# Layer-3 product of the last two row tiles done in plain fp32, with the end-of-kernel schedule and the last output buffer reworked

A Trainium2 kernel in raw Bass, reviewed for correctness before it was run.

## The reference

~~~python
import numpy as np
import jax
import jax.numpy as jnp
def _softmax(x, axis=-1):
    return jax.nn.softmax(x, axis=axis)
def _gelu(x):
    return jax.nn.gelu(x, approximate=True)
def _silu(x):
    return jax.nn.silu(x)
def _sigmoid(x):
    return jax.nn.sigmoid(x)
def _layernorm(x, axis=-1, eps=1e-05):
    m = jnp.mean(x, axis=axis, keepdims=True)
    v = jnp.var(x, axis=axis, keepdims=True)
    return (x - m) / jnp.sqrt(v + eps)
def _scatter_add(tgt, idx, src, axis=0):
    return tgt.at[idx].add(src)
def _segment_sum(src, seg, n):
    return jax.ops.segment_sum(src, seg, n)
kernel_name = 'mk_cond_resid_d4_seqx_r8_13f0e5'
def setup_inputs(seed: int=0):
    np.random.seed(seed)
    _w = jnp.asarray
    def _rec_inputs():
        import jax
        import jax.numpy as jnp
        _rk = jax.random.key(seed)
        x = 7.22e-05 + 1 * jax.random.normal(jax.random.fold_in(_rk, 1), (64, 32, 512), jnp.float32)
        _lenS = 32 - jax.random.randint(jax.random.fold_in(_rk, 7), (64,), 0, max(1, 32 // 4) + 1, jnp.int32)
        _lenS2 = 32 - jax.random.randint(jax.random.fold_in(_rk, 8), (64,), 0, max(1, 32 // 4) + 1, jnp.int32)
        itok_B_2_6 = jax.random.randint(jax.random.fold_in(_rk, 11), (64,), 2, 7, jnp.int32)
        itok_B_0_15 = jax.random.randint(jax.random.fold_in(_rk, 12), (64,), 0, 16, jnp.int32)
        itok_B_0_7 = jax.random.randint(jax.random.fold_in(_rk, 13), (64,), 0, 8, jnp.int32)
        return (x, itok_B_2_6, itok_B_0_15, itok_B_0_7)
    x, itok_B_2_6, itok_B_0_15, itok_B_0_7 = _rec_inputs()
    def _L0_cond_setup():
        import jax, jax.numpy as jnp
        import numpy as np
        B, N, H, F = (4, 64, 512, 1376)
        L, R, RANK = (1, 16, 16)
        SCALE = 0.5
        key = jax.random.key(seed)
        ks = jax.random.split(key, 12)
        nrm = lambda k, shape, fan: jax.random.normal(k, shape, jnp.float32) * fan ** (-0.5)
        inp = {'x': jax.random.normal(ks[0], (B, N, H), jnp.float32), 'W_gate': nrm(ks[1], (F, H), H), 'W_up': nrm(ks[2], (F, H), H), 'W_down': nrm(ks[3], (H, F), F), 'A_gate': nrm(ks[4], (L, R, RANK, H), H), 'B_gate': nrm(ks[5], (L, R, F, RANK), RANK), 'A_up': nrm(ks[6], (L, R, RANK, H), H), 'B_up': nrm(ks[7], (L, R, F, RANK), RANK), 'A_down': nrm(ks[8], (L, R, RANK, F), F), 'B_down': nrm(ks[9], (L, R, H, RANK), RANK), 'lora_indices': jax.random.randint(ks[10], (B,), 0, R), 'layer_idx': 0}
        return inp
    _L0_cond_all = _L0_cond_setup()
    _L0_cond_in = {k: v for k, v in _L0_cond_all.items() if k in ('W_gate', 'W_up', 'W_down', 'A_gate', 'B_gate', 'A_up', 'B_up', 'A_down', 'B_down')}
    del _L0_cond_all
    def _L1_cond_setup():
        import jax, jax.numpy as jnp
        import numpy as np
        B, C, T = (64, 32, 512)
        S, D = (16, 32)
        key = jax.random.key(seed)
        k1, k2, k3 = jax.random.split(key, 3)
        x = jax.random.normal(k1, (B, C, T), dtype=jnp.float32)
        condition = jax.random.randint(k2, (B,), 0, S, dtype=jnp.int64)
        bound = float(np.sqrt(6.0 / C))
        weights = jax.random.uniform(k3, (S, C, D), dtype=jnp.float32, minval=-bound, maxval=bound)
        return {'x': x, 'condition': condition, 'weights': weights}
    _L1_cond_all = _L1_cond_setup()
    _L1_cond_in = {k: v for k, v in _L1_cond_all.items() if k in ('weights',)}
    del _L1_cond_all
    def _L2_cond_setup():
        import jax, jax.numpy as jnp
        import numpy as np
        TOP_K = 2
        LANG_BIAS = 5.0
        SCALING = 32.0 / 16.0
        LANGUAGE_PAD_ID = -1
        key = jax.random.key(seed)
        ks = jax.random.split(key, 6)
        B, T, D, O, E, R = (4, 256, 512, 512, 8, 16)
        x = jax.random.normal(ks[0], (B, T, D), dtype=jnp.float32)
        language_ids = jax.random.randint(ks[1], (B,), 0, E).astype(jnp.int64)
        W = jax.random.normal(ks[2], (O, D), dtype=jnp.float32) * (1.0 / np.sqrt(D))
        Wr = jax.random.normal(ks[3], (E, D), dtype=jnp.float32) * (1.0 / np.sqrt(D))
        A = jax.random.normal(ks[4], (E, R, D), dtype=jnp.float32) * (1.0 / np.sqrt(D))
        Bm = jax.random.normal(ks[5], (O, R), dtype=jnp.float32) * 0.0
        Bm = jnp.broadcast_to(Bm, (E, O, R)) + jax.random.normal(ks[5], (E, O, R), dtype=jnp.float32) * 0.02
        return {'x': x, 'language_ids': language_ids, 'W': W, 'Wr': Wr, 'A': A, 'B': Bm}
    _L2_cond_all = _L2_cond_setup()
    _L2_cond_in = {k: v for k, v in _L2_cond_all.items() if k in ('W', 'Wr', 'A', 'B')}
    del _L2_cond_all
    def _L3_cond_setup():
        import jax, jax.numpy as jnp
        import numpy as np
        NUM_CONDITIONS = 16
        IN_CH = 32
        OUT_CH = 32
        B = 64
        T = 512
        key = jax.random.key(seed)
        k_x, k_w, k_c = jax.random.split(key, 3)
        x = jax.random.normal(k_x, (B, IN_CH, T), dtype=jnp.float32)
        bound = float(np.sqrt(6.0 / IN_CH))
        weights = jax.random.uniform(k_w, (NUM_CONDITIONS, IN_CH, OUT_CH), dtype=jnp.float32, minval=-bound, maxval=bound)
        condition = jax.random.randint(k_c, (B,), 0, NUM_CONDITIONS, dtype=jnp.int64)
        return {'x': x, 'weights': weights, 'condition': condition}
    _L3_cond_all = _L3_cond_setup()
    _L3_cond_in = {k: v for k, v in _L3_cond_all.items() if k in ('weights',)}
    del _L3_cond_all
    return {'x': x, 'itok_B_2_6': itok_B_2_6, 'itok_B_0_15': itok_B_0_15, 'itok_B_0_7': itok_B_0_7, 'L0_cond_W_gate': _L0_cond_in['W_gate'], 'L0_cond_W_up': _L0_cond_in['W_up'], 'L0_cond_W_down': _L0_cond_in['W_down'], 'L0_cond_A_gate': _L0_cond_in['A_gate'], 'L0_cond_B_gate': _L0_cond_in['B_gate'], 'L0_cond_A_up': _L0_cond_in['A_up'], 'L0_cond_B_up': _L0_cond_in['B_up'], 'L0_cond_A_down': _L0_cond_in['A_down'], 'L0_cond_B_down': _L0_cond_in['B_down'], 'L1_cond_weights': _L1_cond_in['weights'], 'L2_cond_W': _L2_cond_in['W'], 'L2_cond_Wr': _L2_cond_in['Wr'], 'L2_cond_A': _L2_cond_in['A'], 'L2_cond_B': _L2_cond_in['B'], 'L3_cond_weights': _L3_cond_in['weights']}
def reference(x, itok_B_2_6, itok_B_0_15, itok_B_0_7, L0_cond_W_gate, L0_cond_W_up, L0_cond_W_down, L0_cond_A_gate, L0_cond_B_gate, L0_cond_A_up, L0_cond_B_up, L0_cond_A_down, L0_cond_B_down, L1_cond_weights, L2_cond_W, L2_cond_Wr, L2_cond_A, L2_cond_B, L3_cond_weights):
    import jax
    import jax.numpy as jnp
    def _L0_cond_ref(x, W_gate, W_up, W_down, A_gate, B_gate, A_up, B_up, A_down, B_down, lora_indices, layer_idx):
        import jax, jax.numpy as jnp
        import numpy as np
        B, N, H, F = (4, 64, 512, 1376)
        L, R, RANK = (1, 16, 16)
        SCALE = 0.5
        def lora_add(base, inp, A, B):
            Ab = A[layer_idx][lora_indices]
            Bb = B[layer_idx][lora_indices]
            t = jnp.einsum('bri,bni->bnr', Ab, inp)
            return base + jnp.einsum('bor,bnr->bno', Bb, t) * SCALE
        gate = lora_add(jnp.einsum('bnh,fh->bnf', x, W_gate), x, A_gate, B_gate)
        up = lora_add(jnp.einsum('bnh,fh->bnf', x, W_up), x, A_up, B_up)
        act = jax.nn.silu(gate) * up
        down = lora_add(jnp.einsum('bnf,hf->bnh', act, W_down), act, A_down, B_down)
        return down
    def _L1_cond_ref(x, condition, weights):
        import jax, jax.numpy as jnp
        import numpy as np
        B, C, T = (64, 32, 512)
        S, D = (16, 32)
        W = weights[condition]
        return jnp.einsum('bct,bcd->bdt', x, W)
    def _L2_cond_ref(x, language_ids, W, Wr, A, B):
        import jax, jax.numpy as jnp
        import numpy as np
        TOP_K = 2
        LANG_BIAS = 5.0
        SCALING = 32.0 / 16.0
        LANGUAGE_PAD_ID = -1
        base = jnp.einsum('btd,od->bto', x, W)
        E = Wr.shape[0]
        logits = jnp.einsum('btd,ed->bte', x.astype(jnp.float32), Wr.astype(jnp.float32))
        expert_targets = language_ids
        valid = expert_targets >= 0
        tgt = jnp.where(valid, expert_targets, 0)
        bias = jax.nn.one_hot(tgt, E, dtype=logits.dtype) * LANG_BIAS
        bias = jnp.where(valid[:, None], bias, 0.0)
        logits = logits + bias[:, None, :]
        topw, topi = jax.lax.top_k(logits, TOP_K)
        weights = jax.nn.softmax(topw, axis=-1)
        gates = jnp.sum(jax.nn.one_hot(topi, E, dtype=weights.dtype) * weights[..., None], axis=-2)
        gates = gates.astype(x.dtype)
        h = jnp.einsum('btd,erd->bter', x, A)
        lora_out = jnp.einsum('bter,bte,eor->bto', h, gates, B)
        return base + SCALING * lora_out
    def _L3_cond_ref(x, weights, condition):
        import jax, jax.numpy as jnp
        import numpy as np
        NUM_CONDITIONS = 16
        IN_CH = 32
        OUT_CH = 32
        B = 64
        T = 512
        W = weights[condition]
        return jnp.einsum('bct,bcd->bdt', x, W)
    x = x + _L0_cond_ref(x, L0_cond_W_gate, L0_cond_W_up, L0_cond_W_down, L0_cond_A_gate, L0_cond_B_gate, L0_cond_A_up, L0_cond_B_up, L0_cond_A_down, L0_cond_B_down, itok_B_2_6, 0)
    x = x + _L1_cond_ref(x, itok_B_0_15, L1_cond_weights)
    x = x + _L2_cond_ref(x, itok_B_0_7, L2_cond_W, L2_cond_Wr, L2_cond_A, L2_cond_B)
    x = x + _L3_cond_ref(x, L3_cond_weights, itok_B_0_15)
    return x
_drawn_inputs = setup_inputs
def setup_inputs(seed=0):
    import zlib
    import numpy as np
    out = dict(_drawn_inputs(seed))
    spreads = {}
    factors = {}
    for name, (base, spread) in spreads.items():
        noise = np.random.default_rng([zlib.crc32(name.encode()), seed]).standard_normal(out[name].shape)
        drawn = base * np.exp(spread * noise) if base else spread * noise
        out[name] = jnp.asarray(drawn.astype(out[name].dtype))
    for name, factor in factors.items():
        out[name] = (out[name] * factor).astype(out[name].dtype)
    return out
~~~

## The kernel before

This version passed the check below.

Parts that the change does not touch are left out, as marked.

~~~python
from contextlib import ExitStack
import numpy as np
import concourse.bass as bass
from concourse import mybir
F32 = mybir.dt.float32
F32R = mybir.dt.float32r
I32 = mybir.dt.int32
U32 = mybir.dt.uint32
ALU = mybir.AluOpType
ACT = mybir.ActivationFunctionType
AX_X = mybir.AxisListType.X
P = 128
BATCHES, CH, H = 64, 32, 512
F = 1376
RANK = 16
ADAPTERS = 16
CONDS = 16
EXPERTS = 8
LORA_SCALE = 0.5
LANG_BIAS = 5.0
SCALING = 2.0
ROWS = BATCHES * CH
HC = H // P
NT = ROWS // P
TB = P // CH
TR = TB * RANK
FC = -(-F // P)
CHUNKS = [(1024, F), (0, 512), (512, 1024)]
NC = len(CHUNKS)
STEPS = NT * NC
AW = 2 * TR
GATE0 = CHUNKS[0][1] - CHUNKS[0][0]
GATE0_PITCH = AW + GATE0 + AW
HALF = H // 2
AD_HALF = TR // 2
D_COLS = HALF + AD_HALF
A_GU = HC * 2 * RANK
A_WORDS = A_GU + FC * RANK
W13_FIRST = 8
WARM_UP = 10
BD = 8
H_HALF = EXPERTS * RANK // 2
# ... lines 43 to 50 left out
CONST_COLS = {}
# ... lines 52 to 59 left out
        "row": p[:, None],
        "iota": np.broadcast_to(np.arange(EXPERTS), (P, EXPERTS)),
        "ident": np.eye(P),
    }
    at = 0
    for name, b in blocks.items():
        CONST_COLS[name] = (at, at + b.shape[1])
        at += b.shape[1]
    return np.concatenate([b.astype(np.float32) for b in blocks.values()], axis=1)
CONSTS = const_array()
ORDER = [(0, 0), (0, 1), (1, 0), (0, 2), (1, 1), (1, 2)] + [(i, n) for i in range(2, NT) for n in range(NC)]
FREE = 6
def step_of(i, n):
    return ORDER.index((i, n))
def slot(s):
    return (0, 1, 2, 0, 1, 0)[s] if s < FREE else (s + 1) % 2
def slot_before(s):
    return max((k for k in range(s) if slot(k) == slot(s)), default=None)
def down_no(s):
    i, n = ORDER[s]
    return i * NC + n
def gu_done(i):
    return step_of(i, NC - 1) + 1
def x_pieces(i):
    return [(0, HC // 2), (HC // 2, HC)] if i == 0 else [(0, HC)]
def wgu_items(n, m):
    return [("wgu", n, m, c) for c in range(HC)]
# ... lines 87 to 91 left out
def plain_loads(s):
# ... lines 93 to 97 left out
    i, n = ORDER[s]
    return [("x", i + 1, 0)] if n == 0 and 2 <= i < NT - 1 else []
def a_items(i):
    return [("a", i, b) for b in range(TB)]
# ... lines 102 to 121 left out
def lane_jobs(s):
    if s <= FREE:
        w1u = wgu_items(1, 1)
        return {-1: first_items(),
# ... lines 126 to 131 left out
                4: [("gate", 4), ("bd", 0)] + wd_items(2) + [("act", 2), ("b", 5), ("x", 2, 0)],
                5: [("tdm", 0), ("td", 0), ("act", 3), ("x1", 0), ("at", 2), ("gate", 5), ("b", 6)],
                6: [("act", 4), ("tm", 2), ("act", 5), ("t", 2), ("adt", 2), ("bd", 1), ("tdm", 1), ("gate", 6),
                    ("b", 7)]}[s]
# ... lines 136 to 158 left out
NO_SPLIT = ("gate", "tm", "tdm", "x1")
def bass_conditioned_residual_chain(nc, x_t, x_rows, it_lora, it_cond, it_lang, wgu, wd, a_all, b_d,
                                    w13, w2ra_t, b2, consts, *rest):
    b_gu, (out,) = rest[:NC], rest[NC:]
    splits = [j for s in range(-1, STEPS + 1) for j in lane_jobs(s) if j[0] not in NO_SPLIT]
    split_no = {j: n + 1 for n, j in enumerate(splits)}
    with ExitStack() as ctx:
        def sb(name, shape, dt=F32, stack=ctx):
            return stack.enter_context(nc.sbuf_tensor(name, [P, *shape], dt))
        def ps(name, shape, stack=ctx):
            return stack.enter_context(nc.psum_tensor(name, [P, *shape], F32))
        def sb_raw(name, shape, stack=ctx):
            with nc.sbuf_tensor(name + "_raw", [P, *shape], F32) as raw:
                pass
            return sb(name, shape, F32R, stack), raw
        def sem(name):
            return ctx.enter_context(nc.semaphore(name))
# ... lines 176 to 182 left out
        x_scratch = nc.dram_tensor("x_after_l0", [ROWS, H], F32, kind="Internal").ap()
        bd_scratch = nc.dram_tensor("bd13", [NT, P, 4 * P], F32, kind="Internal").ap()
# ... lines 185 to 187 left out
        ident = const("ident")
        mem_a = ExitStack()
        a_raw = sb("a_raw", [TB, A_WORDS], F32, mem_a)
        xt0, xt0_raw = sb_raw("xt0", [2, HC, P], mem_a)
        wg0_sb, wg0_raw = sb_raw("wg0_sb", [2, HC, GATE0_PITCH], mem_a)
        wu0_sb, wu0_raw = sb_raw("wu0_sb", [2, HC, GATE0], mem_a)
        w1_sb, w1_raw = sb_raw("w1_sb", [2, 2, HC, width(1)], mem_a)
        w2_sb, w2_raw = sb_raw("w2_sb", [2, 2, HC, width(2)], mem_a)
        xt1, xt1_raw = sb_raw("xt1", [2, HC, P], mem_a)
        xt, xt_raw = (xt0, xt1), (xt0_raw, xt1_raw)
        wd_sb, wd_raw = sb_raw("wd_sb", [FC, 2, 2, AD_HALF + HALF + AD_HALF], mem_a)
        act = sb("act", [2, H], F32, mem_a)
        with nc.sbuf_tensor("a_raw1", [P, TB, A_WORDS], F32) as a_raw1:
            pass
        act_hl = sb("act_hl", [2, 2, HC, P], F32R, mem_a)
        b_sel, b_raw = sb_raw("b_sel", [2, 2, 2 * H], mem_a)
        t_m = sb("t_m", [2, 2, TR], F32, mem_a)
        t_hl = sb("t_hl", [2, 2, P], F32R, mem_a)
        picked = t_m[:, 0, 0, :]
        td = sb("td", [2, TR], F32, mem_a)
        td_hl = sb("td_hl", [P], F32R, mem_a)
        bd_hl, bd_hl_raw = sb_raw("bd_hl", [2, H], mem_a)
        x_res = sb("x_res", [2, H], F32, mem_a)
        w13_raw = sb("w13_raw", [2, 2 * CH], F32, mem_a)
        bd_raw = sb("bd_raw", [2, P], F32, mem_a)
        bd_hl13 = sb("bd_hl13", [2, 2, P], F32R, mem_a)
        mem_a.close()
        banks_a = ExitStack()
        gu_ps = {i: [ps(f"gu_ps{i}_{m}", [H], banks_a) for m in range(2)] for i in (1, 0)}
        down_ps = ps("down_ps", [2, H], banks_a)
        act_t = ps("act_t", [HC, P], banks_a)
        t_ps = ps("t_ps", [HC, P], banks_a)
        banks_a.close()
        x1 = sb("x1", [2, H])
        route = sb("route", [2, 64])
        w2ra_hl, w2ra_raw = sb_raw("w2ra_hl", [2, HC, L2_COLS])
        x2 = sb("x2", [3, H])
        lang5 = sb("lang5", [NT, EXPERTS])
        order = sb("order", [2, EXPERTS], U32)
        bd13_hl = sb("bd13_hl", [BD, 2, 2, P], F32R)
        x1_hl = sb("x1_hl", [2, 2, H], F32R)
        b2_hl, b2_raw = sb_raw("b2_hl", [2, H])
        hg = sb("hg", [2, P])
        hgt_hl = sb("hgt_hl", [2, 2, P], F32R)
        x2t_hl = sb("x2t_hl", [2, 2, HC, P], F32R)
        x3 = sb("x3", [3, H])
        x3_hl = sb("x3_hl", [2, 2, H], F32R)
        y = sb("y", [2, H])
        l1_ps = ps("l1_ps", [H])
        x2t_ps = ps("x2t_ps", [HC, P])
        l2_ps = [ps(f"l2_ps{i}", [2, H]) for i in range(2)]
        hgt_ps = ps("hgt_ps", [H])
        l3_ps = ps("l3_ps", [H])
        def pieces(t):
            return [(0, H)] if t < NT - 1 else [(0, HALF), (HALF, H)]
        def l3_of(t, n):
            a, b = pieces(t)[n]
            return (l3_ps if t < NT - 1 else (l1_ps, hgt_ps)[n])[:, a:b]
        def halves(v, a, b):
            return v[:, a:b].rearrange("p (j n) -> p j n", n=HALF)
        def base_of(t, a, b):
            return l2_ps[t % 2][:, a // HALF:b // HALF, 0:HALF]
        def logits_of(t):
            at = L2_WIDTH[0]
            return l2_ps[t % 2][:, 1, at:at + EXPERTS]
        def h_of(t):
            return l2_ps[t % 2][:, :, HALF:HALF + H_HALF].rearrange("p j (e r) -> p j e r", r=RANK)
        s_const = sem("s_const")
        s_ident = sem("s_ident")
        s_const2 = sem("s_const2")
        s_warm = sem("s_warm")
# ... lines 259 to 286 left out
        s_bdout = sem("s_bdout")
        s_bdin = [sem(f"s_bdin{i}") for i in range(BD)]
        s_x1in = [sem(f"s_x1in{i}") for i in range(2)]
        s_whi = sem("s_whi")
        s_wlo = sem("s_wlo")
        s_lang = sem("s_lang")
        s_bd = sem("s_bd")
        s_bdhi = sem("s_bdhi")
        s_bdlo = sem("s_bdlo")
        s_x1hi = sem("s_x1hi")
        s_x1lo = sem("s_x1lo")
# ... lines 298 to 409 left out
        def _(sp):
# ... lines 411 to 429 left out
            def load_tile(t):
                sp.wait_ge(s_xout[t % 2], 16 * (t // 2 + 1))
                if t >= 2:
                    sp.wait_ge(s_x2, t - 1)
                sp.dma_start(x1[:, t % 2, :], x_scratch[t * P:(t + 1) * P, :]).then_inc(s_x1in[t % 2], 16)
            def store_bd(t):
                sp.wait_ge(s_bdlo, t + 1)
                sp.dma_start(bd_scratch[t, :, :], bd_hl13[:].bitcast(F32).rearrange("p a m n -> p (a m n)")).then_inc(s_bdout, 16)
            def load_bd(t):
                sp.wait_ge(s_bdout, 16 * (t + 1))
                if t >= BD:
                    sp.wait_ge(s_l3, t - BD + 1)
                sp.dma_start(bd13_hl[:, t % BD, :, :, :].bitcast(F32).rearrange("p a m n -> p (a m n)"),
                             bd_scratch[t, :, :]).then_inc(s_bdin[t % BD], 16)
            early = CONST_COLS["ident"][0]
            for s in range(-1, STEPS):
# ... lines 446 to 468 left out
                if s == STEPS - 1:
                    sp.wait_ge(s_gu, chunk_done(1))
                    sp.dma_start(w2_parts(HC)[0], b2).then_inc(s_w[HC], 16)
                    for t in range(3, BD):
                        load_bd(t)
                if s == 4:
# ... lines 475 to 486 left out
            load_tile(2)
            load_tile(3)
            store_tile(NT - 1)
            for t in range(4, NT + 5):
                if t < NT:
                    load_tile(t)
                if BD <= t < NT:
                    load_bd(t)
                if t >= 5:
                    u = t - 5
                    for n, (a, b) in enumerate(pieces(u)):
                        sp.wait_ge(s_y, u + n + 1)
                        sp.dma_start(out[u * P:(u + 1) * P, a:b], y[:, u % 2, a:b]).then_inc(s_out[u % 2], 16)
            for i in range(2):
                sp.wait_ge(s_out[i], 16 * sum(len(pieces(t)) for t in range(i, NT, 2)))
        @block.gpsimd
        def _(pool):
            def gather(dst, table, idx, s):
                nc.gpsimd.indirect_dma_start(
                    out=dst, out_offset=None, in_=table,
                    in_offset=bass.IndirectOffsetOnAxis(ap=idx, axis=0)).then_inc(s, 16)
            def gather_item(it):
                kind = it[0]
                if kind == "a":
                    _, i, b = it
                    if b == 0 and i == 0:
                        pool.wait_ge(s_idx, IDX_BATCH)
                    elif b == 0 and i >= 2:
                        pool.wait_ge(s_lo, s_lo_of(("adt", 0 if i == 2 else i - 1)))
                    at = i * TB + b
                    dst, landed = (a_raw1, s_a1_in) if i == 1 else (a_raw, s_a_in)
                    gather(dst[:, b, :], a_all, idx_batch[:, at:at + 1], landed)
                elif kind == "b":
                    s = it[1]
                    if s == 0:
                        pool.wait_ge(s_idx, IDX_RANK)
                    if s >= 2:
                        pool.wait_ge(s_gu, s - 1)
                    i, n = ORDER[s]
                    gather(parts(it)[0], b_gu[n], idx_rank[:, i:i + 1], landing(it)[0])
                elif kind == "bd":
                    i = it[1]
                    if i >= 1:
                        pool.wait_ge(s_dl, i)
                    gather(parts(it)[0], b_d, idx_rank[:, i:i + 1], landing(it)[0])
                else:
                    t = it[1]
                    if t == 0:
                        pool.wait_ge(s_idx, N_IDX)
                    if t >= 2:
                        pool.wait_ge(s_bd, t - 1)
                    gather(w13_raw[:, t % 2, :], w13, idx_ch[:, t:t + 1], s_w13[t % 2])
            def block_diagonals(t):
                pool.wait_ge(s_w13[t % 2], 16 * (t // 2 + 1))
                if t >= 1:
                    pool.wait_ge(s_bdlo, t)
                for m in range(2):
                    ins = pool.tensor_tensor(
                        bd_raw[:, m, :].rearrange("p (b d) -> p b d", b=TB),
                        w13_raw[:, t % 2, m * CH:(m + 1) * CH].unsqueeze(1).to_broadcast([P, TB, CH]),
                        const("is_ch").unsqueeze(2).to_broadcast([P, TB, CH]), ALU.mult)
                ins.then_inc(s_bd, 1)
            def low_bd(t):
                pool.wait_ge(s_bdhi, t + 1)
                pool.tensor_tensor(bd_hl13[:, 1, :, :], bd_raw[:], bd_hl13[:, 0, :, :].bitcast(F32),
                                   ALU.subtract).then_inc(s_bdlo, 1)
            def low_x1(t):
                pool.wait_ge(s_x1hi, t + 1)
                pool.tensor_tensor(x1_hl[:, t % 2, 1, :], x1[:, t % 2, :],
                                   x1_hl[:, t % 2, 0, :].bitcast(F32), ALU.subtract).then_inc(s_x1lo, 1)
            def low_x3(t):
                pool.wait_ge(s_x3hi, t + 1)
                pool.tensor_tensor(x3_hl[:, t % 2, 1, :], x3[:, t % 3, :],
                                   x3_hl[:, t % 2, 0, :].bitcast(F32), ALU.subtract).then_inc(s_x3lo, 1)
            for s in range(-1, STEPS):
                for job in gathers(s):
                    gather_item(job)
                t = s - W13_FIRST - 2
                if 0 <= t < NT:
                    low_bd(t)
                if 0 <= t + 1 < NT:
                    block_diagonals(t + 1)
                if s == STEPS - 1:
                    low_x1(0)
                    low_x1(1)
            low_x1(2)
            for t in range(3, NT + 4):
                if 4 <= t < NT + 3:
                    low_x3(t - 4)
                if t < NT:
                    low_x1(t)
        @block.scalar
        def _(sc):
            sc.dma_start(itok[:, 0, :], it_lora.partition_broadcast(P)).then_inc(s_const, 16)
            sc.wait_ge(s_warm, 1)
            sc.activation(warm[:], warm[:], ACT.Silu)
            def hi(out_, in_):
                sc.copy(out_, in_).then_inc(s_hi, 1)
            def hi_all(operands):
                for raw, h, _ in operands:
                    ins = sc.copy(h, raw)
                ins.then_inc(s_hi, 1)
            def job_hi(job):
                kind = job[0]
                if kind in ("x1", "tm", "tdm"):
                    return
                if kind == "gate":
# ... lines 594 to 598 left out
                elif kind == "act":
# ... lines 600 to 605 left out
                    for k, j0, j1 in act_blocks(d):
                        ins = sc.copy(act_hl[0:k, d % 2, 0, j0:j1, :], act_t[0:k, j0:j1, :])
                    ins.then_inc(s_hi, 1)
                elif kind == "at":
                    if job[1] == 1:
                        sc.wait_ge(s_a1_in, 16 * TB)
                    else:
                        sc.wait_ge(s_a_in, 16 * TB * max(job[1], 1))
                    hi_all(a_of(job))
# ... lines 615 to 625 left out
                elif kind == "td":
# ... lines 627 to 630 left out
                    hi(td_hl[:], t_ps[:, 2, :])
                else:
                    landed, value = landing(job)
                    sc.wait_ge(landed, value)
                    raw, h, _ = parts(job)
                    hi(h, raw)
            def high_x2t(t):
                sc.wait_ge(s_x2t, t + 1)
                if t >= 2:
                    sc.wait_ge(s_base, t - 1)
                sc.copy(x2t_hl[:, t % 2, 0, :, :], x2t_ps[:]).then_inc(s_x2thi, 1)
            def high_hgt(t):
                sc.wait_ge(s_hgt, t + 1)
                if t >= 2:
                    sc.wait_ge(s_l2, t - 1)
                sc.copy(hgt_hl[:, t % 2, 0, :], hgt_ps[:, 0:P]).then_inc(s_hgthi, 1)
            def high_x3(t):
                if t >= 2:
                    sc.wait_ge(s_l3, t - 1)
                for n, (a, b) in enumerate(pieces(t)):
                    sc.wait_ge(s_x3, t + n + 1)
                    sc.copy(x3_hl[:, t % 2, 0, a:b], x3[:, t % 3, a:b]).then_inc(s_x3hi, 1)
            def exponential(t):
                sc.wait_ge(s_gap, t + 1)
                sc.activation(route[:, t % 2, 17:18], route[:, t % 2, 16:17], ACT.Exp, scale=-1.0).then_inc(s_exp, 1)
            def high_bd(t):
                sc.wait_ge(s_bd, t + 1)
                if t >= 1:
                    sc.wait_ge(s_bdout, 16 * t)
                sc.copy(bd_hl13[:, 0, :, :], bd_raw[:]).then_inc(s_bdhi, 1)
            def high_x1(t):
                if t == 0:
                    sc.wait_ge(s_gu, chunk_done(1))
                sc.wait_ge(s_x1in[t % 2], 16 * (t // 2 + 1))
                if t >= 2:
                    sc.wait_ge(s_l1, t - 1)
                sc.copy(x1_hl[:, t % 2, 0, :], x1[:, t % 2, :]).then_inc(s_x1hi, 1)
            def high_w2(n):
                sc.wait_ge(s_w[n], 16)
                raw, h, _ = w2_parts(n)
                sc.copy(h, raw).then_inc(s_whi, 1)
            for s in range(-1, STEPS + 1):
                for job in lane_jobs(s):
# ... lines 674 to 689 left out
                    high_x2t(0)
            for i in range(NT + 1):
                if i >= 1:
                    high_hgt(i - 1)
                    if i + 1 < NT:
                        high_x2t(i + 1)
                if 1 <= i < NT:
                    exponential(i)
                if 1 <= i < NT - 1:
                    high_x3(i - 1)
                if i + 3 < NT:
                    high_x1(i + 3)
            high_x3(NT - 2)
            high_x3(NT - 1)
        @block.vector
        def _(ve):
            sub = [0]
            def step(ins):
                sub[0] += 1
                ins.then_inc(s_idx, 1)
                ve.wait_ge(s_idx, sub[0])
            def pick(n, mask, k):
                t = BATCHES // k
                step(ve.tensor_tensor(picked.rearrange("p (t k) -> p t k", k=k),
                                      itok[:, n, :].rearrange("p (t k) -> p t k", k=k),
                                      const(mask).unsqueeze(1).to_broadcast([P, t, k]), ALU.mult))
                step(ve.tensor_reduce(sel[:, n, 0:t], picked.rearrange("p (t k) -> p t k", k=k), AX_X, ALU.add))
            def batch_indices():
                ve.wait_ge(s_const, 32)
                step(ve.tensor_scalar(idx_batch[:], itok[:, 0, :], float(P), const("row"), ALU.mult, ALU.add))
                assert sub[0] == IDX_BATCH
            def rank_indices():
                pick(0, "is_rank", TB)
                step(ve.tensor_scalar(idx_rank[:], sel[:, 0, :], float(RANK), const("row_rank"),
                                      ALU.mult, ALU.add))
                assert sub[0] == IDX_RANK
            def tile_indices():
                ve.wait_ge(s_const2, 32)
                pick(1, "is_ch", TB)
                step(ve.tensor_scalar(idx_ch[:], sel[:, 1, :], float(CH), const("row_ch"), ALU.mult, ALU.add))
                pick(2, "is_ch", TB)
                assert sub[0] == N_IDX
            def lo(out_, raw, high):
                return ve.tensor_tensor(out_, raw, high.bitcast(F32), ALU.subtract)
            def mask_t(i):
                ve.wait_ge(s_tx, i + 1)
# ... lines 736 to 755 left out
            def job_lo(job):
# ... lines 757 to 760 left out
                if kind == "tdm":
                    mask_td(job[1])
                    return
                if kind == "x1":
                    i = job[1]
                    ve.wait_ge(s_xin[i % 2], 16 * (i // 2 + 1))
                    ve.wait_ge(s_dl, i + 1)
                    x_i = x_res[:, i % 2, :].rearrange("p (j n) -> p j n", n=HALF)
                    ve.tensor_tensor(x_i, x_i, base_cols(i), ALU.add).then_inc(s_x1, 1)
                    return
                if kind == "gate":
# ... lines 772 to 787 left out
                elif kind == "td":
                    ins = lo(td_hl[TR:, :], t_ps[TR:, 2, :], td_hl[TR:, :])
                else:
                    raw, h, l = parts(job)
                    ins = lo(l, raw, h)
                ins.then_inc(s_lo, 1)
            def add_x2(t):
                ve.wait_ge(s_l1, t + 1)
                if t >= 3:
                    ve.wait_ge(s_x3, t - 2)
                ve.tensor_tensor(x2[:, t % 3, :], x1[:, t % 2, :], l1_ps[:], ALU.add).then_inc(s_x2, 1)
            def low_x2t(t):
                ve.wait_ge(s_x2thi, t + 1)
                ve.tensor_tensor(x2t_hl[:, t % 2, 1, :, :], x2t_ps[:], x2t_hl[:, t % 2, 0, :, :].bitcast(F32),
                                 ALU.subtract).then_inc(s_x2tlo, 1)
            chain = [0]
            def link(ins):
# ... lines 805 to 807 left out
            def routing_parts(t):
                r = route[:, t % 2, :]
                return (r[:, 0:8], r[:, 8:16], r[:, 16:17], r[:, 17:18], r[:, 18:19], r[:, 19:20], r[:, 20:21],
                        r[:, 24:32], r[:, 32:40], r[:, 40:48])
            def route_top(t):
                logits, top, gap, _, _, _, _, ids, _, _ = routing_parts(t)
                ve.wait_ge(s_logits, t + 1)
                if t == 0:
                    ve.wait_ge(s_lang, 2)
                link(ve.tensor_tensor(logits, logits_of(t), lang5[:, t, :], ALU.add))
                link(ve.max(top, logits))
                ve.tensor_tensor(gap, top[:, 0:1], top[:, 1:2], ALU.subtract).then_inc(s_gap, 1)
                link(ve.max_index(order[:, t % 2, :], top, logits))
                link(ve.tensor_copy(ids, order[:, t % 2, :]))
            def route_weights(t):
                _, _, _, e, e1, w0, w1, _, _, _ = routing_parts(t)
                ve.wait_ge(s_exp, t + 1)
                link(ve.tensor_scalar(e1, e, 1.0, 1.0 / SCALING, ALU.add, ALU.mult))
                link(ve.reciprocal(w0, e1))
                link(ve.tensor_tensor(w1, w0, e, ALU.mult))
            def route_gates(t):
                _, _, _, _, _, w0, w1, ids, g0, g1 = routing_parts(t)
                ve.tensor_scalar(g0, const("iota"), ids[:, 0:1], w0, ALU.is_equal, ALU.mult)
                link(ve.tensor_scalar(g1, const("iota"), ids[:, 1:2], w1, ALU.is_equal, ALU.mult))
                link(ve.tensor_tensor(g0, g0, g1, ALU.add))
                if t >= 2:
                    ve.wait_ge(s_hgt, t - 1)
                ve.wait_ge(s_base, t + 1)
                ve.tensor_tensor(hg[:, t % 2, :].rearrange("p (j e r) -> p j e r", j=2, r=RANK), h_of(t),
                                 g0.rearrange("p (j e) -> p j e", j=2).unsqueeze(3).to_broadcast(
                                     [P, 2, EXPERTS // 2, RANK]), ALU.mult).then_inc(s_hg, 1)
            def low_hgt(t):
                ve.wait_ge(s_hgthi, t + 1)
                ve.tensor_tensor(hgt_hl[:, t % 2, 1, :], hgt_ps[:, 0:P], hgt_hl[:, t % 2, 0, :].bitcast(F32),
                                 ALU.subtract).then_inc(s_hgtlo, 1)
            def add_x3(t):
                if t >= 3:
                    ve.wait_ge(s_y, t - 2)
                for n, (a, b) in enumerate(pieces(t)):
                    ve.wait_ge(s_l2, t + n + 1)
                    ve.tensor_tensor(halves(x3[:, t % 3, :], a, b), halves(x2[:, t % 3, :], a, b), base_of(t, a, b),
                                     ALU.add).then_inc(s_x3, 1)
            def low_last_x3():
                t = NT - 1
                for n, (a, b) in enumerate(pieces(t)):
                    ve.wait_ge(s_x3hi, t + n + 1)
                    ve.wait_ge(s_x3lo, t + n)
                    ve.tensor_tensor(x3_hl[:, t % 2, 1, a:b], x3[:, t % 3, a:b],
                                     x3_hl[:, t % 2, 0, a:b].bitcast(F32), ALU.subtract).then_inc(s_x3lo, 1)
            def add_y(t):
                if t >= 2:
                    ve.wait_ge(s_out[t % 2], 16 * (t // 2))
                for n, (a, b) in enumerate(pieces(t)):
                    ve.wait_ge(s_l3, t + n + 1)
                    ve.tensor_tensor(y[:, t % 2, a:b], x3[:, t % 3, a:b], l3_of(t, n),
                                     ALU.add).then_inc(s_y, 1)
            ve.memset(t_hl[:].bitcast(F32), 0.0).then_inc(s_zero, 1)
            ve.memset(warm[:], 0.0).then_inc(s_warm, 1)
            batch_indices()
            def low_w2(n):
                ve.wait_ge(s_whi, n + 1)
                raw, h, l = w2_parts(n)
                lo(l, raw, h).then_inc(s_wlo, 1)
            for s in range(-1, STEPS + 1):
                for job in lane_jobs(s):
                    if job == ("wgu", 0, 0, 2):
                        rank_indices()
                    if job == ("gate", STEPS - 1):
# ... lines 876 to 879 left out
                        ve.tensor_scalar(lang5[:], lang5[:], LANG_BIAS, None, ALU.mult).then_inc(s_lang, 1)
                        add_x2(0)
                    if job == ("tdm", NT - 1):
                        route_top(0)
                        add_x2(1)
                        low_w2(HC)
                        route_weights(0)
                    job_lo(job)
                    if job == ("td", NT - 1):
                        low_x2t(1)
                    if job == ("x1", NT - 1):
                        route_gates(0)
                        add_x2(2)
                if s == 4:
                    tile_indices()
                if s == STEPS - 2:
                    for n in range(HC):
                        low_w2(n)
                if s == STEPS - 1:
                    low_x2t(0)
            for i in range(1, NT - 1):
                low_hgt(i - 1)
                route_top(i)
                low_x2t(i + 1)
                route_weights(i)
                add_x3(i - 1)
                route_gates(i)
                if i + 2 < NT:
                    add_x2(i + 2)
                if i >= 2:
                    add_y(i - 2)
            route_top(NT - 1)
            low_hgt(NT - 2)
            route_weights(NT - 1)
            route_gates(NT - 1)
            add_x3(NT - 2)
            low_hgt(NT - 1)
            add_y(NT - 3)
            add_x3(NT - 1)
            low_last_x3()
            add_y(NT - 2)
            add_y(NT - 1)
        @block.tensor
        def _(pe):
            def product(out_, stationary, moving, start, stop):
                pe.matmul(out_, stationary[0], moving[0], start=start, stop=False, skip_group_check=True)
                pe.matmul(out_, stationary[0], moving[1], start=False, stop=False, skip_group_check=True)
                return pe.matmul(out_, stationary[1], moving[0], start=False, stop=stop, skip_group_check=True)
            def stacked(out_, stationary, moving):
                pe.matmul(out_, stationary, moving[0], start=False, stop=False, skip_group_check=True)
                return pe.matmul(out_, stationary, moving[1], start=False, stop=True, skip_group_check=True)
            def x_of(i, c):
                return xt[i % 2][:, 0, c, :], xt[i % 2][:, 1, c, :]
# ... lines 933 to 937 left out
            def gate(s, c0, c1):
                i, n = ORDER[s]
                out_ = gate_of(s) if n or i < 2 else bank(s, 0)[:, 0:AW + GATE0]
                if c0 == 0 and slot_before(s) is not None:
                    pe.wait_ge(s_mul, slot_before(s) + 1)
# ... lines 943 to 1010 left out
            def down_adapters(i):
                pe.wait_ge(s_lo, max(s_lo_of(("td", i)), s_lo_of(("bd", i))))
                for half in range(2):
                    cols = slice(half * HALF, (half + 1) * HALF)
                    mm = stacked(base_cols(i)[:, half, :], td_hl[:], [bd_hl[:, part, cols] for part in range(2)])
                mm.then_inc(s_dl, 1)
            def mix(bank, t, m, x_hl):
                return product(bank, (bd13_hl[:, t % BD, 0, m, :], bd13_hl[:, t % BD, 1, m, :]),
                               (x_hl[:, t % 2, 0, :], x_hl[:, t % 2, 1, :]), True, True)
            def l1(t):
                pe.wait_ge(s_x1lo, t + 1)
                pe.wait_ge(s_bdin[t % BD], 16 * (t // BD + 1))
                if t == 0:
                    pe.wait_ge(s_mul, STEPS - 1)
                else:
                    pe.wait_ge(s_x2, t)
                mix(l1_ps[:], t, 0, x1_hl).then_inc(s_l1, 1)
            def transpose_x2(t):
                pe.wait_ge(s_x2, t + 1)
# ... lines 1030 to 1033 left out
                mm.then_inc(s_x2t, 1)
            def l2_base(t, half, c0=0, c1=HC):
                if half == 1:
                    pe.wait_ge(s_x2tlo, t + 1)
# ... lines 1038 to 1041 left out
                    if t >= 2:
                        pe.wait_ge(s_x3, t - 1)
                        pe.wait_ge(s_hg, t - 1)
                for c in range(c0, c1):
# ... lines 1046 to 1058 left out
            def experts(t):
# ... lines 1060 to 1062 left out
                for half in range(2):
                    cols = slice(half * HALF, (half + 1) * HALF)
                    mm = product(l2_ps[t % 2][:, half, 0:HALF], (hgt_hl[:, t % 2, 0, :], hgt_hl[:, t % 2, 1, :]),
                                 (b2_hl[:, 0, cols], b2_hl[:, 1, cols]), False, True)
                    if half == 1 or len(pieces(t)) == 2:
                        mm.then_inc(s_l2, 1)
            def l3(t):
                if t == NT - 1:
                    pe.wait_ge(s_x2, NT)
                    pe.wait_ge(s_hgtlo, NT)
                elif t >= 1:
                    pe.wait_ge(s_y, t)
                for n, (a, b) in enumerate(pieces(t)):
                    pe.wait_ge(s_x3lo, t + n + 1)
                    mix(l3_of(t, n), t, 1, x3_hl[:, :, :, a:b]).then_inc(s_l3, 1)
            def whole(part, s):
                part(s, 0, HC)
            pe.wait_ge(s_zero, 1)
            for k in range(WARM_UP):
                pe.matmul(act_t[:], t_hl[:, 0, 0, :], t_hl[:], start=True, stop=True, skip_group_check=True)
            whole(gate, 0)
            whole(up, 0)
            whole(gate, 2)
            whole(up, 2)
            gate(1, 0, HC // 2)
            x_a(0)
            gate(1, HC // 2, HC)
# ... lines 1090 to 1127 left out
            for s in range(FREE + 1, STEPS):
# ... lines 1129 to 1140 left out
                if n == 0:
                    transpose_t(i)
                else:
                    adapters(s)
                if s == STEPS - 1:
# ... lines 1146 to 1149 left out
            transpose_act(STEPS - 1)
            l2_base(0, 1)
            l1(1)
            down(STEPS - 1)
            transpose_x2(1)
            l2_base(0, 0, 0, 1)
            transpose_td(NT - 1)
            l2_base(0, 0, 1, HC - 1)
            down_adapters(NT - 1)
            l2_base(0, 0, HC - 1, HC)
            l1(2)
            for i in range(1, NT - 2):
                l2_base(i, 1)
                transpose_hg(i - 1)
                transpose_x2(i + 1)
                l2_base(i, 0)
                experts(i - 1)
                if i >= 2:
                    l3(i - 2)
                l1(i + 2)
            l2_base(NT - 2, 1)
            transpose_hg(NT - 3)
            transpose_x2(NT - 1)
            l2_base(NT - 2, 0, 0, HC // 2)
            experts(NT - 3)
            l2_base(NT - 2, 0, HC // 2, HC)
            l3(NT - 4)
            l2_base(NT - 1, 1)
            transpose_hg(NT - 2)
            l2_base(NT - 1, 0)
            experts(NT - 2)
            transpose_hg(NT - 1)
            l3(NT - 3)
            experts(NT - 1)
            l3(NT - 2)
            l3(NT - 1)
IDX_BATCH = 1
IDX_RANK = IDX_BATCH + 3
N_IDX = IDX_RANK + 3 + 2
CHUNKS_AT = [sum(width(k) for k in range(n)) for n in range(NC)]
def act_blocks(s):
    ks = [cw(f) for f in pieces_of(s % NC)]
    full = sum(k == P for k in ks)
    return [(P, 0, full)] + [(k, full, full + 1) for k in ks[full:]]
def kernel(**inputs):
# ... lines 1195 to 1222 left out
    }
    for n, (c0, c1) in enumerate(CHUNKS):
        arrays[f"b_gu{n}"] = np.concatenate([m[:, c0:c1] for m in (b_gate, b_up)], axis=1)
    arrays = {k: np.ascontiguousarray(v) for k, v in arrays.items()}
    nc = bacc.Bacc("TRN2", target_bir_lowering=False, num_devices=1)
    args = [nc.dram_tensor(k, v.shape, mybir.dt.from_np(v.dtype), kind="ExternalInput").ap()
            for k, v in arrays.items()]
    args.append(nc.dram_tensor("out", (ROWS, H), F32, kind="ExternalOutput").ap())
# ... lines 1231 to 1234 left out
~~~

## The change

The tail of the kernel is a serial chain, and for the last two row tiles the high/low float32r split of `x3` lies on it. The change computes the layer-3 product of tiles 14 and 15 with one fp32 matmul that reads `x3` directly, so their high and low copies disappear. The unsplit fp32 weights travel through the existing block-diagonal scratch path in the slot that held the high part. The last tile writes its result into the free `x1` slot instead of waiting for a `y` slot, and the last trips of the vector and tensor programs are reordered to shorten the tail.

~~~diff
--- before.py
+++ after.py
@@ -68,8 +68,9 @@
     return np.concatenate([b.astype(np.float32) for b in blocks.values()], axis=1)
 CONSTS = const_array()
 ORDER = [(0, 0), (0, 1), (1, 0), (0, 2), (1, 1), (1, 2)] + [(i, n) for i in range(2, NT) for n in range(NC)]
 FREE = 6
+PLAIN = NT - 2
 def step_of(i, n):
     return ORDER.index((i, n))
 def slot(s):
     return (0, 1, 2, 0, 1, 0)[s] if s < FREE else (s + 1) % 2
@@ -209,9 +210,9 @@
         bd_hl, bd_hl_raw = sb_raw("bd_hl", [2, H], mem_a)
         x_res = sb("x_res", [2, H], F32, mem_a)
         w13_raw = sb("w13_raw", [2, 2 * CH], F32, mem_a)
         bd_raw = sb("bd_raw", [2, P], F32, mem_a)
-        bd_hl13 = sb("bd_hl13", [2, 2, P], F32R, mem_a)
+        bd_hl13, bd_plain = sb_raw("bd_hl13", [2, 2, P], mem_a)
         mem_a.close()
         banks_a = ExitStack()
         gu_ps = {i: [ps(f"gu_ps{i}_{m}", [H], banks_a) for m in range(2)] for i in (1, 0)}
         down_ps = ps("down_ps", [2, H], banks_a)
@@ -223,9 +224,9 @@
         w2ra_hl, w2ra_raw = sb_raw("w2ra_hl", [2, HC, L2_COLS])
         x2 = sb("x2", [3, H])
         lang5 = sb("lang5", [NT, EXPERTS])
         order = sb("order", [2, EXPERTS], U32)
-        bd13_hl = sb("bd13_hl", [BD, 2, 2, P], F32R)
+        bd13_hl, bd13_plain = sb_raw("bd13_hl", [BD, 2, 2, P])
         x1_hl = sb("x1_hl", [2, 2, H], F32R)
         b2_hl, b2_raw = sb_raw("b2_hl", [2, H])
         hg = sb("hg", [2, P])
         hgt_hl = sb("hgt_hl", [2, 2, P], F32R)
@@ -242,8 +243,10 @@
             return [(0, H)] if t < NT - 1 else [(0, HALF), (HALF, H)]
         def l3_of(t, n):
             a, b = pieces(t)[n]
             return (l3_ps if t < NT - 1 else (l1_ps, hgt_ps)[n])[:, a:b]
+        def y_of(t):
+            return y[:, t % 2, :] if t < NT - 1 else x1[:, t % 2, :]
         def halves(v, a, b):
             return v[:, a:b].rearrange("p (j n) -> p j n", n=HALF)
         def base_of(t, a, b):
             return l2_ps[t % 2][:, a // HALF:b // HALF, 0:HALF]
@@ -495,9 +498,9 @@
                 if t >= 5:
                     u = t - 5
                     for n, (a, b) in enumerate(pieces(u)):
                         sp.wait_ge(s_y, u + n + 1)
-                        sp.dma_start(out[u * P:(u + 1) * P, a:b], y[:, u % 2, a:b]).then_inc(s_out[u % 2], 16)
+                        sp.dma_start(out[u * P:(u + 1) * P, a:b], y_of(u)[:, a:b]).then_inc(s_out[u % 2], 16)
             for i in range(2):
                 sp.wait_ge(s_out[i], 16 * sum(len(pieces(t)) for t in range(i, NT, 2)))
         @block.gpsimd
         def _(pool):
@@ -547,10 +550,11 @@
                         const("is_ch").unsqueeze(2).to_broadcast([P, TB, CH]), ALU.mult)
                 ins.then_inc(s_bd, 1)
             def low_bd(t):
                 pool.wait_ge(s_bdhi, t + 1)
-                pool.tensor_tensor(bd_hl13[:, 1, :, :], bd_raw[:], bd_hl13[:, 0, :, :].bitcast(F32),
-                                   ALU.subtract).then_inc(s_bdlo, 1)
+                split = slice(0, 2 if t < PLAIN else 1)
+                pool.tensor_tensor(bd_hl13[:, 1, split, :], bd_raw[:, split, :],
+                                   bd_hl13[:, 0, split, :].bitcast(F32), ALU.subtract).then_inc(s_bdlo, 1)
             def low_x1(t):
                 pool.wait_ge(s_x1hi, t + 1)
                 pool.tensor_tensor(x1_hl[:, t % 2, 1, :], x1[:, t % 2, :],
                                    x1_hl[:, t % 2, 0, :].bitcast(F32), ALU.subtract).then_inc(s_x1lo, 1)
@@ -569,10 +573,10 @@
                 if s == STEPS - 1:
                     low_x1(0)
                     low_x1(1)
             low_x1(2)
-            for t in range(3, NT + 4):
-                if 4 <= t < NT + 3:
+            for t in range(3, PLAIN + 4):
+                if t >= 4:
                     low_x3(t - 4)
                 if t < NT:
                     low_x1(t)
         @block.scalar
@@ -646,19 +650,22 @@
                 sc.copy(hgt_hl[:, t % 2, 0, :], hgt_ps[:, 0:P]).then_inc(s_hgthi, 1)
             def high_x3(t):
                 if t >= 2:
                     sc.wait_ge(s_l3, t - 1)
-                for n, (a, b) in enumerate(pieces(t)):
-                    sc.wait_ge(s_x3, t + n + 1)
-                    sc.copy(x3_hl[:, t % 2, 0, a:b], x3[:, t % 3, a:b]).then_inc(s_x3hi, 1)
+                sc.wait_ge(s_x3, t + 1)
+                sc.copy(x3_hl[:, t % 2, 0, :], x3[:, t % 3, :]).then_inc(s_x3hi, 1)
             def exponential(t):
                 sc.wait_ge(s_gap, t + 1)
                 sc.activation(route[:, t % 2, 17:18], route[:, t % 2, 16:17], ACT.Exp, scale=-1.0).then_inc(s_exp, 1)
             def high_bd(t):
                 sc.wait_ge(s_bd, t + 1)
                 if t >= 1:
                     sc.wait_ge(s_bdout, 16 * t)
-                sc.copy(bd_hl13[:, 0, :, :], bd_raw[:]).then_inc(s_bdhi, 1)
+                if t < PLAIN:
+                    sc.copy(bd_hl13[:, 0, :, :], bd_raw[:]).then_inc(s_bdhi, 1)
+                else:
+                    sc.copy(bd_hl13[:, 0, 0, :], bd_raw[:, 0, :])
+                    sc.copy(bd_plain[:, 0, 1, :], bd_raw[:, 1, :]).then_inc(s_bdhi, 1)
             def high_x1(t):
                 if t == 0:
                     sc.wait_ge(s_gu, chunk_done(1))
                 sc.wait_ge(s_x1in[t % 2], 16 * (t // 2 + 1))
@@ -698,10 +705,8 @@
                 if 1 <= i < NT - 1:
                     high_x3(i - 1)
                 if i + 3 < NT:
                     high_x1(i + 3)
-            high_x3(NT - 2)
-            high_x3(NT - 1)
         @block.vector
         def _(ve):
             sub = [0]
             def step(ins):
@@ -846,22 +851,14 @@
                 for n, (a, b) in enumerate(pieces(t)):
                     ve.wait_ge(s_l2, t + n + 1)
                     ve.tensor_tensor(halves(x3[:, t % 3, :], a, b), halves(x2[:, t % 3, :], a, b), base_of(t, a, b),
                                      ALU.add).then_inc(s_x3, 1)
-            def low_last_x3():
-                t = NT - 1
-                for n, (a, b) in enumerate(pieces(t)):
-                    ve.wait_ge(s_x3hi, t + n + 1)
-                    ve.wait_ge(s_x3lo, t + n)
-                    ve.tensor_tensor(x3_hl[:, t % 2, 1, a:b], x3[:, t % 3, a:b],
-                                     x3_hl[:, t % 2, 0, a:b].bitcast(F32), ALU.subtract).then_inc(s_x3lo, 1)
             def add_y(t):
-                if t >= 2:
+                if 2 <= t < NT - 1:
                     ve.wait_ge(s_out[t % 2], 16 * (t // 2))
                 for n, (a, b) in enumerate(pieces(t)):
                     ve.wait_ge(s_l3, t + n + 1)
-                    ve.tensor_tensor(y[:, t % 2, a:b], x3[:, t % 3, a:b], l3_of(t, n),
-                                     ALU.add).then_inc(s_y, 1)
+                    ve.tensor_tensor(y_of(t)[:, a:b], x3[:, t % 3, a:b], l3_of(t, n), ALU.add).then_inc(s_y, 1)
             ve.memset(t_hl[:].bitcast(F32), 0.0).then_inc(s_zero, 1)
             ve.memset(warm[:], 0.0).then_inc(s_warm, 1)
             batch_indices()
             def low_w2(n):
@@ -896,28 +893,33 @@
                     for n in range(HC):
                         low_w2(n)
                 if s == STEPS - 1:
                     low_x2t(0)
-            for i in range(1, NT - 1):
+            for i in range(1, NT - 2):
                 low_hgt(i - 1)
                 route_top(i)
                 low_x2t(i + 1)
                 route_weights(i)
                 add_x3(i - 1)
                 route_gates(i)
-                if i + 2 < NT:
-                    add_x2(i + 2)
+                add_x2(i + 2)
                 if i >= 2:
                     add_y(i - 2)
+            low_hgt(NT - 3)
+            route_top(NT - 2)
+            add_x3(NT - 3)
+            low_x2t(NT - 1)
+            route_weights(NT - 2)
+            route_gates(NT - 2)
             route_top(NT - 1)
             low_hgt(NT - 2)
+            add_y(NT - 4)
             route_weights(NT - 1)
             route_gates(NT - 1)
             add_x3(NT - 2)
             low_hgt(NT - 1)
             add_y(NT - 3)
             add_x3(NT - 1)
-            low_last_x3()
             add_y(NT - 2)
             add_y(NT - 1)
         @block.tensor
         def _(pe):
@@ -1071,11 +1073,16 @@
                     pe.wait_ge(s_x2, NT)
                     pe.wait_ge(s_hgtlo, NT)
                 elif t >= 1:
                     pe.wait_ge(s_y, t)
+                if t < PLAIN:
+                    pe.wait_ge(s_x3lo, t + 1)
+                    mix(l3_of(t, 0), t, 1, x3_hl).then_inc(s_l3, 1)
+                    return
                 for n, (a, b) in enumerate(pieces(t)):
-                    pe.wait_ge(s_x3lo, t + n + 1)
-                    mix(l3_of(t, n), t, 1, x3_hl[:, :, :, a:b]).then_inc(s_l3, 1)
+                    pe.wait_ge(s_x3, t + n + 1)
+                    pe.matmul(l3_of(t, n), bd13_plain[:, t % BD, 0, 1, :], x3[:, t % 3, a:b],
+                              start=True, stop=True, skip_group_check=True).then_inc(s_l3, 1)
             def whole(part, s):
                 part(s, 0, HC)
             pe.wait_ge(s_zero, 1)
             for k in range(WARM_UP):
@@ -1169,14 +1176,14 @@
                 l1(i + 2)
             l2_base(NT - 2, 1)
             transpose_hg(NT - 3)
             transpose_x2(NT - 1)
-            l2_base(NT - 2, 0, 0, HC // 2)
+            l2_base(NT - 2, 0, 0, 1)
             experts(NT - 3)
-            l2_base(NT - 2, 0, HC // 2, HC)
-            l3(NT - 4)
+            l2_base(NT - 2, 0, 1, HC)
             l2_base(NT - 1, 1)
             transpose_hg(NT - 2)
+            l3(NT - 4)
             l2_base(NT - 1, 0)
             experts(NT - 2)
             transpose_hg(NT - 1)
             l3(NT - 3)
~~~

## The check

The check is the build for the chip, then a run in the instruction-level simulator with its race detector on. The run must end, and the outputs must be finite and agree with the reference within bounds. The ways it can end:

A. it passes
B. a data race: two accesses to the same memory (SBUF, PSUM or DRAM) that nothing orders, a PSUM bank conflict among them
C. a semaphore race: a wait that different increments can meet, or an increment or clear that is not ordered with a wait and can change what the wait sees
D. deadlock or hang: instructions wait on each other for ever, whether the build finds the cycle, the simulator stops, or the run times out
E. NaN or inf turns up in an output or on the way
F. wrong values: finite, but they differ from the reference by more than the check allows
G. a read of memory that was never written or still holds another tile's data, or an access out of bounds
H. the build refuses the kernel: no space, an operand or instruction that the hardware rules do not allow, or a check of the builder such as low-precision accumulation
I. the chip stops the program with an error

## The review, before the run

`NT` is 16 and `PLAIN` is 14, so tiles 0 to 13 keep the split and tiles 14 and 15 take the fp32 path.

**Split counts.** ACT runs `high_x3(i - 1)` for i = 1..14, which covers tiles 0..13. Pool runs `low_x3(t - 4)` for t = 4..17, also 0..13. `s_x3lo` ends at 14, and the largest wait on it is `t + 1` = 14 in `l3(13)`. Pool is now its only incrementer.

**Weights, tiles 14 and 15.**
- `high_bd` waits `s_bdout >= 16*t`, so the previous store has finished reading `bd_hl13`.
- Its two copies share one increment, on the second. `hi_all` already uses this form.
- `bd_plain` aliases block (0,1). `low_bd` narrows to m = 0, and block (1,1) keeps tile 13's low part, which is initialised and unused.
- `store_bd` waits `s_bdlo`, which follows both engines.
- `block_diagonals(t+1)` rewrites `bd_raw` only after `s_bdlo`, hence after both ACT reads.
- `l3` reads `bd13_plain[:, t % BD, 0, 1, :]`, which matches the `p (a m n)` layout.
- `l3` has no `s_bdin` wait, but `l1(14)` and `l1(15)` wait `s_bdin[6]` and `s_bdin[7]` for 32 earlier on the same engine.

**x3 read directly.** `s_x3` reaches 15 after tile 14, then 16 and 17 for tile 15's pieces. The waits `t + n + 1` are 15, 16 and 17. Slots 2 and 0 have no later writer.

**x1 as last output.** `add_y(15)` overwrites `x1` slot 1.
- Its readers are `high_x1(15)`, `low_x1(15)` and `add_x2(15)`.
- They chain through `s_x1hi`, `s_x1lo`, `s_l1` and `s_x2`. `l3(15)` waits `s_x2 >= 16`, and `add_y(15)` waits `s_l3`.
- There is no tile 17 load. The two output pieces are disjoint columns.

**s_out.** Dropping tile 15's wait is correct, because tile 13 still owns `y` slot 1. Tile 13's and tile 15's stores may overlap, but the only later wait on `s_out[1]` is the total, 16*9 = 144. `add_y(13)` waits 96, which only tiles 1 to 11 can supply.

**PSUM.**
- `l3(14)` uses `l3_ps` after `s_y >= 14`.
- `l3(15)` uses `l1_ps` and `hgt_ps` after `s_x2` and `s_hgtlo` reach 16.
- `l2_base(15,1)` reuses `l2_ps[1]` after `s_x3 >= 14` and `s_hg >= 14`.
- `experts(13)`, now after one chunk of `l2_base(14,0)`, writes the other `l2_ps` pair.

**Deadlock in the new order.**
- Vector's `add_x3(13)` needs `experts(13)`, which needs `low_hgt(13)`. That is earlier on vector.
- `low_x2t(15)` needs `transpose_x2(15)`, which PE issues before `experts(13)`.
- `l2_base(15,1)` needs `add_x3(13)` and `low_x2t(15)`; both precede anything on vector that needs it.
- `transpose_hg(14)` needs `route_gates(14)`. The delayed `l3(12)` follows it, and `add_y(12)` comes after `low_hgt(14)`.
- `l3(13)` waits `s_y >= 13`, met by `add_y(12)`. `low_hgt(15)` precedes `add_y(13)`, so `experts(15)` can run.
- `l3(14)` waits `s_y >= 14`, met by `add_y(13)`.
- `high_x3(13)` needs only `l3(11)` and `add_x3(13)`. No cycle appears.

**Shapes and numerics.** The matmul takes [128,128] by [128,512] or [128,256], both operands F32, with output of at most one bank and `start=True`. It drops the three-product float32r approximation, so accuracy should not fall.

**Least trust.** The aliased handles deserve the least trust. `bd_plain` is written but never read by that name, and `bd13_plain` is read but never written by that name. Correctness rests on `sb_raw` giving the same address and on tools that follow addresses. Existing raw/high pairs already rely on the shared address, and the allocation is immediate.

Chances: A 0.88, B 0.03, C 0.01, D 0.02, E 0.01, F 0.01, G 0.02, H 0.02, I 0.00.

Forecast: A.

## The result

The version read memory that it had not written, or went out of bounds.

~~~text
RuntimeError: Attempt to read data for sbuf tensor bd_hl13 (id: 43) accessed memory that's potentially conflicting with
  - bd_hl13_raw (line 172, 
~~~

## The repair

A later version passed the same check. Against the failing version:

~~~diff
--- before.py
+++ after.py
@@ -205,33 +205,33 @@
         t_m = sb("t_m", [2, 2, TR], F32, mem_a)
         t_hl = sb("t_hl", [2, 2, P], F32R, mem_a)
         picked = t_m[:, 0, 0, :]
         td = sb("td", [2, TR], F32, mem_a)
         td_hl = sb("td_hl", [P], F32R, mem_a)
         bd_hl, bd_hl_raw = sb_raw("bd_hl", [2, H], mem_a)
         x_res = sb("x_res", [2, H], F32, mem_a)
         w13_raw = sb("w13_raw", [2, 2 * CH], F32, mem_a)
         bd_raw = sb("bd_raw", [2, P], F32, mem_a)
-        bd_hl13, bd_plain = sb_raw("bd_hl13", [2, 2, P], mem_a)
+        bd_hl13 = sb("bd_hl13", [2, 2, P], F32R, mem_a)
         mem_a.close()
         banks_a = ExitStack()
         gu_ps = {i: [ps(f"gu_ps{i}_{m}", [H], banks_a) for m in range(2)] for i in (1, 0)}
         down_ps = ps("down_ps", [2, H], banks_a)
         act_t = ps("act_t", [HC, P], banks_a)
         t_ps = ps("t_ps", [HC, P], banks_a)
         banks_a.close()
         x1 = sb("x1", [2, H])
         route = sb("route", [2, 64])
         w2ra_hl, w2ra_raw = sb_raw("w2ra_hl", [2, HC, L2_COLS])
         x2 = sb("x2", [3, H])
         lang5 = sb("lang5", [NT, EXPERTS])
         order = sb("order", [2, EXPERTS], U32)
-        bd13_hl, bd13_plain = sb_raw("bd13_hl", [BD, 2, 2, P])
+        bd13_hl = sb("bd13_hl", [BD, 2, 2, P], F32R)
         x1_hl = sb("x1_hl", [2, 2, H], F32R)
         b2_hl, b2_raw = sb_raw("b2_hl", [2, H])
         hg = sb("hg", [2, P])
         hgt_hl = sb("hgt_hl", [2, 2, P], F32R)
         x2t_hl = sb("x2t_hl", [2, 2, HC, P], F32R)
         x3 = sb("x3", [3, H])
         x3_hl = sb("x3_hl", [2, 2, H], F32R)
         y = sb("y", [2, H])
         l1_ps = ps("l1_ps", [H])
@@ -658,19 +658,19 @@
                 sc.activation(route[:, t % 2, 17:18], route[:, t % 2, 16:17], ACT.Exp, scale=-1.0).then_inc(s_exp, 1)
             def high_bd(t):
                 sc.wait_ge(s_bd, t + 1)
                 if t >= 1:
                     sc.wait_ge(s_bdout, 16 * t)
                 if t < PLAIN:
                     sc.copy(bd_hl13[:, 0, :, :], bd_raw[:]).then_inc(s_bdhi, 1)
                 else:
                     sc.copy(bd_hl13[:, 0, 0, :], bd_raw[:, 0, :])
-                    sc.copy(bd_plain[:, 0, 1, :], bd_raw[:, 1, :]).then_inc(s_bdhi, 1)
+                    sc.copy(bd_hl13[:, 0, 1, :].bitcast(F32), bd_raw[:, 1, :]).then_inc(s_bdhi, 1)
             def high_x1(t):
                 if t == 0:
                     sc.wait_ge(s_gu, chunk_done(1))
                 sc.wait_ge(s_x1in[t % 2], 16 * (t // 2 + 1))
                 if t >= 2:
                     sc.wait_ge(s_l1, t - 1)
                 sc.copy(x1_hl[:, t % 2, 0, :], x1[:, t % 2, :]).then_inc(s_x1hi, 1)
             def high_w2(n):
                 sc.wait_ge(s_w[n], 16)
@@ -1074,19 +1074,19 @@
                     pe.wait_ge(s_hgtlo, NT)
                 elif t >= 1:
                     pe.wait_ge(s_y, t)
                 if t < PLAIN:
                     pe.wait_ge(s_x3lo, t + 1)
                     mix(l3_of(t, 0), t, 1, x3_hl).then_inc(s_l3, 1)
                     return
                 for n, (a, b) in enumerate(pieces(t)):
                     pe.wait_ge(s_x3, t + n + 1)
-                    pe.matmul(l3_of(t, n), bd13_plain[:, t % BD, 0, 1, :], x3[:, t % 3, a:b],
+                    pe.matmul(l3_of(t, n), bd13_hl[:, t % BD, 0, 1, :].bitcast(F32), x3[:, t % 3, a:b],
                               start=True, stop=True, skip_group_check=True).then_inc(s_l3, 1)
             def whole(part, s):
                 part(s, 0, HC)
             pe.wait_ge(s_zero, 1)
             for k in range(WARM_UP):
                 pe.matmul(act_t[:], t_hl[:, 0, 0, :], t_hl[:], start=True, stop=True, skip_group_check=True)
             whole(gate, 0)
             whole(up, 0)
             whole(gate, 2)
~~~

## Which parts matter

Each of these was run through the same check:

- only the part of the repair at lines 667 to 667 (from `sc.copy(bd_plain[:, 0, 1, :], bd_raw[:, 1, :]).then_inc(s_bdhi, 1)`) of the failing version: read memory that it had not written, or went out of bounds ("RuntimeError: Attempt to read data for sbuf tensor bd13_hl_raw (id: 51) accessed memory that's potentially conflicting with /   - bd13_hl (line 168, ")
- only the part of the repair at lines 1083 to 1083 (from `pe.matmul(l3_of(t, n), bd13_plain[:, t % BD, 0, 1, :], x3[:, t % 3, a:`) of the failing version: read memory that it had not written, or went out of bounds, as before
- the repair without its part at lines 214 to 214 (from `bd_hl13, bd_plain = sb_raw("bd_hl13", [2, 2, P], mem_a)`) of the failing version: passed the check
- the repair without its part at lines 228 to 228 (from `bd13_hl, bd13_plain = sb_raw("bd13_hl", [BD, 2, 2, P])`) of the failing version: passed the check

## Why

`sb_raw` makes two handles over one piece of SBUF. It allocates `name + "_raw"`, frees it at once, and allocates `name` in its place. The change began to write such memory through one handle and read it through the other, in two places. The simulator can refuse a read of bytes that still belong to another tensor, and it then judges by handle, not by address alone.

**First place, `bd_hl13`.** `NT` is 2048 / 128 = 16, so `PLAIN` is 14. For tiles 0 to 13 every printed write of the buffer goes through `bd_hl13`. At tile 14 `high_bd` takes its new branch:

- `sc.copy(bd_hl13[:, 0, 0, :], bd_raw[:, 0, :])` writes block (0,0) through `bd_hl13`.
- `sc.copy(bd_plain[:, 0, 1, :], bd_raw[:, 1, :])` writes block (0,1) through `bd_hl13_raw`.
- Of this buffer, `low_bd` reads only `bd_hl13[:, 0, split, :]` with `split` being `slice(0, 1)`, so it does not touch block (0,1).
- `store_bd` reads the whole buffer as `bd_hl13[:].bitcast(F32)`. Block (0,1) now belongs to `bd_hl13_raw`.

That fits the message: a read for `bd_hl13` conflicting with `bd_hl13_raw (line 172`. Counting lines, 172 is `with nc.sbuf_tensor(name + "_raw", ...)` in `sb_raw`, so the tool names where the other handle was made. It does not name the reading instruction. That `store_bd(14)` is the one follows from the code, if ownership is kept per byte.

**Second place, `bd13_hl`.** `load_bd` lands the block through `bd13_hl`. The new matmul in `l3` reads `bd13_plain[:, t % BD, 0, 1, :]`, which is `bd13_hl_raw`. For `l3(14)` that is slot 6. With only the line in `high_bd` repaired, the run stopped on exactly this: a read for `bd13_hl_raw` conflicting with `bd13_hl (line 168`. Line 168 is the allocation inside `sb`.

**What the repair does.** Two lines matter. The copy becomes `bd_hl13[:, 0, 1, :].bitcast(F32)` and the matmul operand becomes `bd13_hl[:, t % BD, 0, 1, :].bitcast(F32)`. Each byte is then written and read through one tensor, and the F32 view keeps the unsplit value.

The runs of parts agree. Either line alone still fails: the matmul line alone leaves the first fault as before, and the copy line alone uncovers the second. The two declarations, going back from `sb_raw` to `sb`, are tidying: leaving out either one still passed. Leaving out both at once was not run.

The waits, the semaphore counts, `y_of` and the new schedule are untouched by the repair, and the product stays in fp32; all passed with it.

If the two handles do share an address, the repair moves the same values through the same bytes in the same order. It then satisfies the checker's ownership rule and changes no data. The overlap is what the message reports. That the two start addresses are equal is inferred from `sb_raw`; no run prints them.

## On a chip

Probably only the checker objects: the SBUF page of the Trainium skill describes an engine operand as a start address with steps and counts, and its DMA page has a descriptor carry an address, so the chip would see the same bytes under either handle. This also rests on `sb_raw` giving both handles one address, which the code suggests. The failing version was not run on a chip.

## The review in hindsight

The review reached the right place and then let it go. It wrote that "`bd_plain` is written but never read by that name, and `bd13_plain` is read but never written by that name". That is the fault, in both directions. It then closed the point with "Existing raw/high pairs already rely on the shared address" and gave G 0.02.

The assumption was that the old pairs also cross handles between a write and its read. The printed lines point the other way for the layer-2 weights, although `w2_parts` itself is left out. `sp.dma_start(w2_parts(HC)[0], b2)` lands data through the first handle that `w2_parts` gives, and `high_w2` and `low_w2` read it as `raw` from the same `w2_parts`. The high and low results are written as `h` and `l`, by their names the other handle. So on these lines the data that lands is read through the handle that wrote it.

A second step was right but stopped short: "`store_bd` waits `s_bdlo`, which follows both engines". That settles the order, but not the handle. Setting the operand `bd_hl13[:].bitcast(F32)` beside the write to `bd_plain[:, 0, 1, :]` would have shown the mismatch, given that the simulator can refuse a read of bytes that belong to another tensor.

No run contradicts the checks of order, counts and numerics: the repaired version changes the handle in two operands and the two declarations, keeps the rest, and passed.

## What to carry to other kernels

When two tensor handles cover the same SBUF bytes, follow each byte from its last write to its next read and compare the handles, besides the addresses and semaphores. A read through the other handle can be refused in the simulator even when the data is in place and ordered. To read an F32R buffer as F32, use `bitcast` on the handle that owns it. Check every hop of such a value, since here the copy and the matmul each failed on their own.
